# A change to a kernel

A Trainium2 kernel in raw Bass. Each change is traced through the code before it is run; then its result is given, and at the end why.

## The inputs

From the reference program:

~~~python
kernel_name = 'mk_audio_tower_d1_tok_audfeat512_r4_913191'
~~~

The reference program's inputs, by name, type and shape:

~~~text
x: float32 [16, 32, 750]
L0_tok_W_ve: float32 [128, 32]
L0_tok_b_ve: float32 [128]
L0_tok_W_lin: float32 [128, 128]
L0_tok_b_lin: float32 [128]
L0_attn_wq: float32 [128, 128]
L0_attn_bq: float32 [128]
L0_attn_wk: float32 [128, 128]
L0_attn_bk: float32 [128]
L0_attn_wv: float32 [128, 128]
L0_attn_bv: float32 [128]
L0_attn_wg: float32 [128, 128]
L0_attn_bg: float32 [128]
L0_ffn_Wr: float32 [128, 8]
L0_ffn_W1: float32 [8, 128, 512]
L0_ffn_b1: float32 [8, 512]
L0_ffn_W2: float32 [8, 512, 128]
L0_ffn_b2: float32 [8, 128]
~~~

## The kernel

This version passes the check below. Parts that the changes do not touch are left out, as marked.

~~~python
from contextlib import ExitStack
import numpy as np
import concourse.bass as bass
from concourse import mybir
F32 = mybir.dt.float32
BF16 = mybir.dt.bfloat16
I32 = mybir.dt.int32
U32 = mybir.dt.uint32
ALU = mybir.AluOpType
ACT = mybir.ActivationFunctionType
AX_X = mybir.AxisListType.X
B, CH, T, D = 16, 32, 750, 128
H, DH = 8, 16
C = 125
NC = T // C
HALF = NC // 2
N = B * T
E, F, CAP = 8, 512, 1024
# ... lines 19 to 53 left out
        own, after, before = 0 <= n < B, n + 1 < B, n >= 1
# ... lines 55 to 76 left out
AT = {u: k for k, u in enumerate(ORDER)}
# ... lines 78 to 130 left out
    return np.ascontiguousarray(np.concatenate(cols, axis=1))
def program(nc, x, w1, b1, w2, b2, consts, bias_row, out):
# ... lines 133 to 138 left out
    with ExitStack() as ctx:
# ... lines 140 to 197 left out
        bank = [p1(f"bank{k}", [128, 512]) for k in range(BANKS)]
# ... lines 199 to 243 left out
        def half_of(k):
            return slice(k * HALF * C, (k + 1) * HALF * C)
# ... lines 246 to 297 left out
        def _(pe):
# ... lines 299 to 380 left out
            def norm_units(j):
# ... lines 382 to 385 left out
                for k in range(2):
                    ps = claim(f"n{k}", j)
                    pe.matmul(ps[:, 0:HALF * C], a_blk[:, :], smooth[:, j, half_of(k)], start=True,
# ... lines 389 to 396 left out
            def spread_units(j):
                pe.wait_ge(rstd_spread, j + 1)
                for k in range(2):
                    ps = claim(f"r{k}", j)
                    for c in range(HALF):
                        m = pe.transpose(ps[:, chunk(c)],
                                         rstd_wide[:, k * HALF + c, :, :].rearrange("p b c -> p (b c)"), ident[0:C, 0:C])
                    m.then_inc(filled[f"r{k}"], 1)
            def feature_units(it, k):
# ... lines 406 to 408 left out
                for name, w, at in (("q", 0, 0), ("k", 1, 64)):
                    ps = claim(f"{name}{k}", it)
                    pe.matmul(ps[:, 0:HALF * C], w_raw[at:at + CH + 2, w, :], e_in[slot][at:at + CH + 2, half_of(k)],
                              start=True, stop=True).then_inc(filled[f"{name}{k}"], 1)
            def gate_units(it):
                for k, at in enumerate((0, 64)):
                    ps = claim(f"g{k}", it)
                    pe.matmul(ps[:, 0:HALF * C], w_raw[at:at + CH + 2, 3, :],
                              e_in[it % PER_BLOCK][at:at + CH + 2, half_of(k)],
                              start=True, stop=True).then_inc(filled[f"g{k}"], 1)
            def token_units(it, name, w):
                ps = [claim(f"{name}{k}", it) for k in range(2)]
                for c in range(HALF):
                    for k, at in enumerate((0, 64)):
                        m = pe.matmul(ps[k][0:C, c * D:(c + 1) * D],
                                      e_in[it % PER_BLOCK][at:at + CH + 2, chunk(k * HALF + c)],
                                      w_raw[at:at + CH + 2, w, :], start=True, stop=True)
                        if c == HALF - 1:
# ... lines 427 to 438 left out
            def output_units(it):
                slot = it % PER_BLOCK
                pe.wait_ge(r_loaded[slot], (it // PER_BLOCK + 1) * 32)
                ps = [claim(f"o{k}", it) for k in range(2)]
                for c in range(HALF):
                    for k, at in enumerate((0, 64)):
                        pe.matmul(ps[k][0:C, c * (D + E):(c + 1) * (D + E)],
                                  r_in[slot][at:at + CH + 1, chunk(k * HALF + c)], h_w[at:at + CH + 1, :],
                                  start=(c == 0), stop=False, skip_group_check=True)
                pe.wait_ge(gated, pair_no(it, PAIRS - 1) + 1)
                for k in range(2):
                    for c in range(HALF):
                        m = pe.matmul(ps[k][0:C, c * (D + E):(c + 1) * (D + E)], attn[it % 2][:, chunk(k * HALF + c)],
                                      o_rhs[:, :], start=False, stop=True, skip_group_check=True)
                    m.then_inc(filled[f"o{k}"], 1)
            def fill(n):
                for k in range(n):
                    pe.matmul(ps_score[:, 3, :], const("centre"), const("projections"), start=True, stop=True)
            norm_units(0)
            variance_unit(0)
            projection_weights()
            spread_units(0)
            fill(2)
            pe.wait_ge(setup_act, 4)
            def step(n, own, after, before, last):
                if own is not None:
                    state_unit(own)
                    scores(own, 1)
                if after is not None:
                    feature_units(after, 0)
                    feature_units(after, 1)
                if n in SPREAD_AT:
                    spread_units(SPREAD_AT[n])
                if own is not None:
                    values(own, 0)
                    scores(own, 2)
                if before is not None:
                    output_units(before)
                if after is not None:
                    gate_units(after)
                if n in NORM_AT:
                    norm_units(NORM_AT[n])
                if own is None and after is not None:
                    fill(1)
                if own is not None:
                    values(own, 1)
                if after is not None:
                    token_units(after, "t", 1)
                    scores(after, 0)
                    token_units(after, "v", 2)
                if own is not None:
# ... lines 490 to 496 stand in the diff
            act.dma_start(xin[:, 0, :], x_rows[0:128, :]).then_inc(x_in[0], 16)
            for j in range(1, BLOCKS):
                act.dma_start(xin[:, j, :], x_rows[j * 128:(j + 1) * 128, :]).then_inc(x_in[j], 16)
            act.wait_ge(diff_done, 1)
            act.activation(root_table[:, :], keep9[:, 0:1], ACT.Sqrt)
            act.wait_ge(setup_pe, 1)
            act.activation(we_d[:, 0:CH], bank[1][:, 0:CH], ACT.Copy, scale=0.5 * ALPHA)
            act.activation(we_d[:, CH:CH + 1], bank[1][:, CH:CH + 1], ACT.Identity, bias=const("lin_bias"))
            act.copy(o_rhs[:, D:D + E], bank[2][:, 0:E]).then_inc(setup_act, 1)
            act.wait_ge(setup_pe, 2)
            act.copy(wec_d[:, :], bank[3][:, 0:CH + 1]).then_inc(setup_act, 1)
            act.wait_ge(setup_pe, 3)
            act.wait_ge(squares_set, 1)
            act.activation(a_twice[:, :], bank[0][:, 128:129], ACT.Copy, scale=2.0)
            act.activation(b_eps[:, :], bank[2][0:C, 0:1], ACT.Identity, bias=const("eps", C),
                           scale=1.0 / D).then_inc(setup_act, 1)
            act.wait_ge(setup_pe, 4)
            act.copy(h_w[0:CH + 1, :], ps_score[0:CH + 1, 0, 0:D + E])
            act.copy(h_w[64:64 + CH + 1, :], ps_score[64:64 + CH + 1, 0, 0:D + E])
            act.wait_ge(read["w"], 1)
            act.activation(root[:, :], var_tok[:, :, :].rearrange("p c b -> p (c b)"), ACT.Sqrt).then_inc(rooted, 1)
            act.wait_ge(setup_pe, 5)
            for at in (0, 64):
                i = act.copy(w_raw[at:at + CH + 1, :, :].rearrange("p k d -> p (k d)"), ps_score[at:at + CH + 1, 1, :])
            i.then_inc(setup_act, 1)
            def bank_of(unit, no):
                return bank[AT[(unit, no)] % BANKS]
            def high_scores(it, p):
                no = pair_no(it, p)
                act.wait_ge(high_scored, no + 1)
                if no >= 2:
                    act.wait_ge(valued, no - 1)
                act.copy(prob[no % 2][:, 2:4, :, :].rearrange("p g c i -> p g (c i)"),
                         ps_score[0:C, 2:4, 0:4 * C]).then_inc(high_copied, 1)
            def features(it):
                if it >= 2:
                    act.wait_ge(valued, (it - 1) * PAIRS)
                for k in range(2):
                    for name, kept in (("q", q), ("k", k_feat)):
                        act.wait_ge(filled[f"{name}{k}"], it + 1)
                        act.copy(kept[it % 2][:, half_of(k)], bank_of(f"{name}{k}", it)[:, 0:HALF * C]
                                 ).then_inc(read[f"{name}{k}"], 1)
                act.wait_ge(read["q0"], it + 1)
                act.wait_ge(read["q1"], it + 1)
                for parity in range(2):
                    i = act.activation(q_split[it % 2][:, parity, :], q[it % 2][:, :], ACT.Copy,
                                       scale=const("parity")[:, parity:parity + 1])
                i.then_inc(split_done, 1)
            def rows(it, k):
# ... lines 546 to 550 left out
                act.copy(row_sb[it % ROW_BUFS][:, k * HALF:(k + 1) * HALF, 0:D + E],
                         bank_of(f"o{k}", it)[0:C, 0:HALF * (D + E)].rearrange("p (c d) -> p c d", d=D + E)
                         ).then_inc(read[f"o{k}"], 1)
            def gates(it):
                if it >= 2:
                    act.wait_ge(gated, (it - 1) * PAIRS)
                for k in range(2):
                    act.wait_ge(filled[f"g{k}"], it + 1)
                    act.activation(gate[it % 2][:, half_of(k)], bank_of(f"g{k}", it)[:, 0:HALF * C],
                                   ACT.Silu).then_inc(read[f"g{k}"], 1)
            def values_out(it, k):
# ... lines 562 to 564 left out
                own_half = v_split[it % 2][:, k * HALF:(k + 1) * HALF, :].rearrange("p c (e y) -> p c e y", e=2)
                act.copy(own_half[:, :, :, 0:D].rearrange("p c e (g z) -> p c e g z", z=2 * DH)[:, :, :, :, 0:DH],
                         bank_of(f"v{k}", it)[0:C, 0:HALF * D].rearrange("p (c g e d) -> p c e g d", c=HALF, e=2, d=DH)
                         ).then_inc(read[f"v{k}"], 1)
            def keep_rstd(j):
# ... lines 570 to 572 left out
                for k in range(2):
                    act.wait_ge(normed, 2 * j + k + 1)
                    act.copy(rstd_rows[j % 2][:, half_of(k)], bank_of(f"r{k}", j)[:, 0:HALF * C]
                             ).then_inc(read[f"r{k}"], 1)
            def keep_logits(it):
                act.wait_ge(row_done, it + 1)
                act.copy(logits[:, :, it * E:(it + 1) * E], row_sb[it % ROW_BUFS][:, :, D:D + E]).then_inc(logits_kept, 1)
# ... lines 580 to 607 left out
        def _(pool):
# ... lines 609 to 618 left out
            def high_mask(it, p):
# ... lines 620 to 622 left out
                pool.tensor_tensor(scores, scores, const("mask", C)[:, H // 2 * C:].rearrange("p (g i) -> p g i", g=2)
                                   .unsqueeze(2).broadcast_to([C, 2, 2, 2 * C]), ALU.mult).then_inc(high_masked, 1)
# ... lines 625 to 636 left out
            def decay_gate(it):
                pool.wait_ge(read["g1"], it + 1)
                g = gate[it % 2][:, :].rearrange("p (c i) -> p c i", i=C)
                pool.tensor_tensor(g, g, const("gate_decay").unsqueeze(1).broadcast_to([D, NC, C]),
                                   ALU.mult).then_inc(gate_done, 1)
# ... lines 642 to 662 left out
        def _(dve):
# ... lines 664 to 669 left out
            def smooth_diff(j):
# ... lines 671 to 673 left out
                dve.tensor_tensor(diff[:, 1:T], xin[:, j, 1:T], xin[:, j, 0:T - 1], ALU.subtract).then_inc(diff_done, 1)
            def smooth_forward(j):
                dve.wait_ge(diff_done, 2 * j + 2)
                dve.tensor_scalar(last_diff[:, :], diff[:, T - 1:T], 1.0 / ALPHA, None, ALU.mult).then_inc(diff_done, 1)
                if j:
                    dve.wait_ge(smooth_done, j)
                dve.tensor_tensor_scan(fwd[:, :], keep9[:, :], diff[:, :], 0.0, ALU.mult, ALU.add).then_inc(fwd_done, 1)
            def smooth_backward(j):
                dve.wait_ge(diff_done, 2 * j + 3)
                dve.tensor_tensor_scan(bwd[:, ::-1], keep9[:, :], diff[:, ::-1], last_diff[:, 0:1], ALU.mult,
# ... lines 684 to 688 left out
            def norm_products(j):
# ... lines 690 to 695 left out
                for k in range(2):
                    dve.wait_ge(filled[f"n{k}"], j + 1)
                    dve.scalar_tensor_tensor(prod[:, half_of(k)], bank_of(f"n{k}", j)[:, 0:HALF * C], a_twice[:, 0:1],
                                             smooth[:, j, half_of(k)], ALU.add, ALU.mult).then_inc(read[f"n{k}"], 1)
# ... lines 700 to 704 left out
            def first_roots():
# ... lines 706 to 709 left out
                dve.scalar_tensor_tensor(root_step[:, 0, :], root_guess[:, :], -0.5, root_guess[:, :], ALU.mult,
                                         ALU.mult).then_inc(root_stepped, 1)
                dve.wait_ge(root_stepped, 2)
                dve.tensor_tensor(root_step[:, 1, :], root_step[:, 0, :], var, ALU.mult).then_inc(root_stepped, 1)
                dve.wait_ge(root_stepped, 3)
                dve.scalar_tensor_tensor(rstd_tok[:, :, :].rearrange("p c b -> p (c b)"), root_step[:, 1, :], 1.5,
                                         root_guess[:, :], ALU.add, ALU.mult).then_inc(rstd1_done, 1)
# ... lines 717 to 723 left out
            def norm_rows(j):
# ... lines 725 to 727 left out
                for k in range(2):
                    dve.wait_ge(filled[f"r{k}"], j + 1)
                    dve.tensor_tensor(s_norm[j % 2][:, half_of(k)], bank_of(f"r{k}", j)[:, 0:HALF * C],
                                      smooth[:, j, half_of(k)], ALU.mult).then_inc(normed, 1)
            def low_scores(it, p):
# ... lines 733 to 736 left out
                dve.tensor_tensor(prob[no % 2][:, 0:2, :, :],
                                  ps_score[0:C, 0:2, 0:4 * C].rearrange("p g (c i) -> p g c i", c=2),
                                  const("mask", C)[:, 0:H // 2 * C].rearrange("p (g i) -> p g i", g=2)
                                  .unsqueeze(2).broadcast_to([C, 2, 2, 2 * C]), ALU.mult).then_inc(low_masked, 1)
            def gated_out(it, p):
# ... lines 742 to 757 left out
                dve.tensor_tensor(attn[it % 2][:, pair(p)], o[:, 0:2 * C], gate[it % 2][:, pair(p)],
                                  ALU.mult).then_inc(gated, 1)
            def states(it):
# ... lines 761 to 764 left out
                dve.tensor_tensor(products[:, :, :],
                                  bank_of("s", it)[:, 0:(NC - 1) * 32].rearrange("p (m v) -> p v m", v=32),
                                  const("pair_decay").unsqueeze(2).broadcast_to([D, 32, NC - 1]),
                                  ALU.mult).then_inc(read["s"], 1)
                dve.wait_ge(read["s"], it + 1)
                dve.tensor_tensor_scan(state[:, :, :].rearrange("p v m -> p (v m)"), const("state_decay"),
                                       products[:, :, :].rearrange("p v m -> p (v m)"), 0.0, ALU.mult,
                                       ALU.add).then_inc(state_done, 1)
            def keys(it):
                if it:
                    dve.wait_ge(filled["s"], it)
                for k in range(2):
                    dve.wait_ge(filled[f"t{k}"], it + 1)
                    dve.tensor_tensor(k_tok[:, k * HALF:(k + 1) * HALF, :],
                                      bank_of(f"t{k}", it)[0:C, 0:HALF * D].rearrange("p (c d) -> p c d", d=D),
                                      const("k_decay", C).unsqueeze(1).broadcast_to([C, HALF, D]),
                                      ALU.mult).then_inc(read[f"t{k}"], 1)
            def norm_stats(it, k):
                src = row_sb[it % ROW_BUFS]
                dve.wait_ge(read[f"o{k}"], it + 1)
                for c in range(k * HALF, (k + 1) * HALF):
# ... lines 786 to 796 left out
            def finish_rows(it):
                row = row_sb[it % ROW_BUFS]
                dve.wait_ge(rstd2_done, it + 1)
                dve.scalar_tensor_tensor(row[:, :, MEAN_AT], moments2[:, :, 0], -1.0, row[:, :, RSTD_AT],
                                         ALU.mult, ALU.mult)
                dve.tensor_tensor(row[:, :, D:D + E], row[:, :, D:D + E],
                                  row[:, :, RSTD_AT].unsqueeze(2).broadcast_to([C, NC, E]), ALU.mult
# ... lines 804 to 809 left out
            dve.tensor_tensor(a_blk[:, :], bank[0][:, 0:128], const("same_item"), ALU.mult).then_inc(squares_set, 1)
# ... lines 811 to 814 left out
            first_roots()
            spread_rstd(0)
            norm_rows(0)
            smooth_backward(1)
            smooth_sum(1)
            def step(n, own, after, before, last):
                j = SMOOTH_AT.get(n)
                if own is not None:
                    states(own)
                    low_scores(own, 1)
                if n - 1 in SMOOTH_AT:
                    smooth_sum(SMOOTH_AT[n - 1])
                    norm_stats(last, 0)
                    norm_stats(last, 1)
                if last is not None:
                    norm_moments(last)
                if j:
                    smooth_diff(j)
                if n in SPREAD_AT:
                    norm_rows(SPREAD_AT[n])
                if own is not None:
                    gated_out(own, 0)
                    low_scores(own, 2)
                if last is not None:
                    finish_rows(last)
                if j:
                    smooth_forward(j)
                if n in NORM_AT:
                    norm_products(NORM_AT[n])
                if own is not None:
                    gated_out(own, 1)
                if after is not None:
                    keys(after)
                    low_scores(after, 0)
                if j:
                    smooth_backward(j)
                if before is not None and not j:
                    norm_stats(before, 0)
                    norm_stats(before, 1)
                if own is not None:
                    gated_out(own, 2)
                if n in POWER_AT:
                    spread_rstd(POWER_AT[n])
            all_steps(step)
        stage1.close()
        def s2(name, shape, dt=F32):
            return ctx.enter_context(nc.sbuf_tensor(name, shape, dt))
        lg_rows = s2("lg_rows", [128, T])
        scratch = s2("scratch", [128, T])
# ... lines 864 to 872 stand in the diff
        exp_sum = s2("exp_sum", [128, 1])
        exp_sums = s2("exp_sums", [128, E])
        inv_sum = s2("inv_sum", [128, E])
        low = s2("low", [128, 1])
        width = [s2(f"width{k}", [128, 1]) for k in range(2)]
        thresholds = [s2(f"thresholds{k}", [128, 3]) for k in range(2)]
        not_left = s2("not_left", [128, 4])
        counts = s2("counts", [128, 2])
        sign_sums = s2("sign_sums", [128, 2])
        passed = s2("passed", [128, 3])
        n_passed = s2("n_passed", [128, 1])
        sure = s2("sure", [128, T])
        band = s2("band", [128, T])
        offsets = s2("offsets", [128, 2])
        sure_rank = s2("sure_rank", [128, T])
        band_rank = s2("band_rank", [128, T])
        place = s2("place", [128, T])
        place_tok = s2("place_tok", [C, E, TILES], I32)
        block_int = s2("block_int", [C, E, TILES], I32)
        slot_int = s2("slot_int", [C, E, TILES], I32)
        block16 = s2("block16", [C, E, TILES], BF16)
        slot16 = s2("slot16", [C, E, TILES], BF16)
        slot_hot = [s2(f"slot_hot{k}", [C, RUNS, 128, RUN], BF16) for k in range(2)]
        block_hot = s2("block_hot", [C, RUNS, G, RUN], BF16)
        block_val = [s2(f"block_val{k}", [C, RUNS, 2 * G, RUN], BF16) for k in range(2)]
        carrier = s2("carrier", [1, 1])
        idx_tile = s2("idx_tile", [128, G])
        idx = [s2(f"idx{k}", [128, G], U32) for k in range(2)]
        idx_add = [s2(f"idx_add{k}", [128, G], U32) for k in range(2)]
        taken = [s2(f"taken{k}", [128, G, ROW]) for k in range(2)]
        takenN = s2("takenN", [128, G, D])
        takenT = s2("takenT", [D, CAP])
        hidden = s2("hidden", [128, FT, CAP])
        weight_exp = s2("weight_exp", [128, G])
        weight = s2("weight", [128, G])
        y_sum = s2("y_sum", [128, G, D])
        y = [s2(f"y{k}", [128, G, D]) for k in range(2)]
        w1_sb = [s2(f"w1_sb{k}", [D, F]) for k in range(2)]
        w2_sb = [s2(f"w2_sb{k}", [128, FT, D]) for k in range(2)]
        b1_sb = [s2(f"b1_sb{k}", [128, FT]) for k in range(2)]
        b2_sb = [s2(f"b2_sb{k}", [128, D]) for k in range(2)]
        banks = [psum(f"bank2_{k}", [128, 512]) for k in range(8)]
        ps_idx, ps_T, ps_H, ps_slot, ps_Y = banks[0], banks[1:3], banks[3:5], banks[5], banks[6:8]
        turned = sem("turned")
        lg_copied = sem("lg_copied")
        dve_step = sem("dve_step")
        ends_turned = sem("ends_turned")
        ends_done = sem("ends_done")
        ends_spread = sem("ends_spread")
# ... lines 922 to 954 left out
        y_ps = sem("y_ps")
        y_step = sem("y_step")
        y_done = sem("y_done")
        added = [sem(f"added{k}") for k in range(2)]
        weights_in = [sem(f"weights_in{k}") for k in range(2)]
        def final(it, last):
            return last and it.slot == 1
        def parts(it, last):
            if final(it, last):
                return (0, 4, ps_Y[0]), (4, 6, ps_Y[1]), (6, 8, ps_T[0])
            return (0, 4, ps_Y[0]), (4, 8, ps_Y[1])
        def all_experts(eng, step):
            step(item(0), False)
            step(item(1), False)
            with eng.Fori(1, E // 2 - 1) as i:
                step(Item(i * 2, i, 0), False)
                step(Item(i * 2 + 1, i, 1), False)
            step(item(E - 2), True)
            step(item(E - 1), True)
        @block.sync
        def _(sp):
            def load(it):
                one = bass.ds(it.no, 1)
                got = weights_in[it.slot]
                if not early(it, 2):
                    sp.wait_ge(hidden_done, 8 * (it.no - 1))
                sp.dma_start(w1_sb[it.slot][:, :], w1[one].rearrange("a d f -> (a d) f")).then_inc(got, 16)
                sp.dma_start(b1_sb[it.slot][:, :], b1[one].rearrange("a (p t) -> (a p) t", t=FT)).then_inc(got, 16)
                if not early(it, 2):
                    sp.wait_ge(y_ps, 2 * (it.no - 1))
                sp.dma_start(w2_sb[it.slot][:, :, :], w2[one].rearrange("a (p t) d -> (a p) t d", t=FT)).then_inc(got, 16)
                if not early(it, 2):
                    sp.wait_ge(y_done, 2 * (it.no - 1))
                sp.dma_start(b2_sb[it.slot][:, :], b2[one].broadcast_to([128, D])).then_inc(got, 16)
            sp.wait_ge(logits_kept, B)
            load(item(0))
            load(item(1))
            with sp.Fori(1, E // 2) as i:
                load(Item(i * 2, i, 0))
                load(Item(i * 2 + 1, i, 1))
        @block.tensor
        def _(pe):
            def keep_warm(n, to, width=512):
                for k in range(n):
                    pe.matmul(to[:, 0:width], const("centre"), const("projections")[:, 0:width], start=True, stop=True)
            pe.wait_ge(logits_kept, B)
            for c in range(NC):
                m = pe.transpose(banks[c // HALF][:, chunk(c % HALF)], logits[:, c, :], ident[0:C, 0:C])
# ... lines 1003 to 1016 stand in the diff
                    pe.wait_ge(thresholds_set, r + 1)
                    pe.matmul(banks[5][:, 0:3], const("same_expert"), const("sign_base"), start=True, stop=False,
                              skip_group_check=True)
                    keep_warm(5, banks[7], 128)
                    pe.wait_ge(counted_act, r + 1)
                    pe.matmul(banks[5][:, 1:3], const("same_expert"), sign_sums[:, :], start=False, stop=False,
                              skip_group_check=True)
                    pe.wait_ge(counted_dve, r + 1)
                    pe.matmul(banks[5][:, 0:2], const("same_twice"), counts[:, :], start=False, stop=True,
                              skip_group_check=True).then_inc(totals_done, 1)
                    keep_warm(2, banks[7], 128)
            keep_warm(6, banks[7])
            pe.wait_ge(rows_ranked, 1)
            pe.matmul(banks[4][:, 0:1], const("earlier_row"), sure_rank[:, T - 1:T], start=True, stop=True)
            pe.matmul(banks[4][:, 1:2], const("earlier_row"), band_rank[:, T - 1:T], start=True, stop=False,
                      skip_group_check=True)
            pe.matmul(banks[4][:, 1:2], const("same_expert"), sure_rank[:, T - 1:T], start=False, stop=True,
                      skip_group_check=True).then_inc(offsets_done, 1)
            keep_warm(3, banks[3])
            pe.wait_ge(place_done, 1)
            for c in range(NC):
                m = pe.transpose(banks[6 + c // 4][0:C, (c % 4) * 128:(c % 4 + 1) * 128], place[:, chunk(c)], ident)
                if c in (3, NC - 1):
                    m.then_inc(place_turned, 1)
            keep_warm(5, banks[3])
            def index(it):
                pe.wait_ge(idx_done, it.no)
                for t in range(TILES):
                    if t % (TILES // HOT_PARTS) == 0:
                        if early(it, 1) and t:
                            keep_warm(1, banks[3])
                        pe.wait_ge(hot_done, it.no * HOT_PARTS + t // (TILES // HOT_PARTS) + 1)
                    m = pe.matmul(ps_idx[:, 0:2 * G], slot_hot[it.slot][:, t // RUN, :, t % RUN],
                                  block_val[it.slot][:, t // RUN, :, t % RUN],
                                  start=(t == 0), stop=(t == TILES - 1))
                m.then_inc(idx_ps, 1)
            index(item(0))
            keep_warm(4, banks[3])
            pe.wait_ge(exp_sums_done, 1)
            pe.matmul(banks[4][:, 0:E], const("ones"), exp_sums[:, :], start=True, stop=True).then_inc(sums_spread, 1)
            keep_warm(8, banks[3])
            pe.wait_ge(inverse_done, 1)
            def step(it, last):
                def turn(k):
                    pe.wait_ge(taken_normed, it.no * 2 + k + 1)
                    pe.wait_ge(takenT_done, it.no * 2)
                    for g in range(4):
                        m = pe.transpose(ps_T[k][:, g * 128:(g + 1) * 128], takenN[:, 4 * k + g, :], ident)
                    m.then_inc(taken_turned, 1)
                turn(0)
                if not final(it, last):
                    index(Item(it.no + 1, it.pair + it.slot, 1 - it.slot))
                pe.wait_ge(weights_in[it.slot], it.pair * 64 + 64)
                def first_layer(k):
                    pe.wait_ge(takenT_done, it.no * 2 + k + 1)
                    for f in range(FT):
                        u = k * FT + f
                        pe.wait_ge(hidden_done, it.no * 8 + max(u - 1, 0))
                        pe.matmul(ps_H[u % 2][:, :], w1_sb[it.slot][:, f * 128:(f + 1) * 128],
                                  takenT[:, k * 512:(k + 1) * 512], start=True, stop=True).then_inc(hidden_ps, 1)
                def second_layer(lo, hi, ps):
                    pe.wait_ge(hidden_done, it.no * 8 + 4 + lo // 4 * 4)
                    pe.wait_ge(y_done, it.no * 2)
                    for g in range(lo, hi):
                        for f in range(FT):
                            m = pe.matmul(ps[:, (g - lo) * D:(g - lo + 1) * D], hidden[:, f, g * 128:(g + 1) * 128],
                                          w2_sb[it.slot][:, f, :], start=(f == 0), stop=(f == FT - 1),
                                          skip_group_check=True)
                    m.then_inc(y_ps, 1)
                first, *rest = parts(it, last)
                if not early(it, 1):
                    turn(1)
                first_layer(0)
                if early(it, 1):
                    turn(1)
                second_layer(*first)
                first_layer(1)
                for part in rest:
                    second_layer(*part)
# ... lines 1096 to 1101 stand in the diff
                    act.wait_ge(thresholds_set, r + 1)
                    act.activation(scratch_act[:, :], lg_rows[:, :], ACT.Sign, bias=thresholds[j % 2][:, 2:3], scale=-1.0,
                                   accum_out=sign_sums[:, 1:2])
                    act.activation(scratch_act_part[:, :], lg_rows[:, DVE_PART:T], ACT.Sign, bias=thresholds[j % 2][:, 1:2],
                                   scale=-1.0, accum_out=sign_sums[:, 0:1]).then_inc(counted_act, 1)
            act.wait_ge(top_done, 1)
            act.wait_ge(counted_act, ROUNDS)
            act.activation(scratch_act[:, :], lg_rows[:, :], ACT.Exp, bias=neg_top[:, 0:1],
                           accum_out=exp_sum[:, :]).then_inc(exp_done, 1)
            def normalise(it, k):
                act.wait_ge(taken_in[it.slot][k], it.pair * 64 + 64)
                act.wait_ge(taken_turned, it.no * 2)
                for g in range(4 * k, 4 * k + 4):
                    i = act.activation(takenN[:, g, :], taken[it.slot][:, g, 0:D], ACT.Identity,
                                       bias=taken[it.slot][:, g, MEAN_AT:MEAN_AT + 1],
                                       scale=taken[it.slot][:, g, RSTD_AT:RSTD_AT + 1])
                i.then_inc(taken_normed, 1)
            def weights_of(it, groups=slice(0, G)):
                for half in range(groups.start // 4, groups.stop // 4):
                    act.wait_ge(taken_in[it.slot][half], it.pair * 64 + 64)
                act.wait_ge(weight_done, it.no)
                act.activation(weight_exp[:, groups],
                               taken[it.slot][:, groups, bass.ds(it.no + D, 1)].rearrange("p g a -> p (g a)"),
                               ACT.Exp, bias=neg_top[:, bass.ds(it.no + 1, 1)]
                               ).then_inc(half_weights if groups.stop < G else weight_step, 1)
            def step(it, last):
                def copy_turned(k):
                    act.wait_ge(taken_turned, it.no * 2 + k + 1)
                    act.wait_ge(hidden_ps, it.no * 8)
                    act.copy(takenT[:, k * 512:(k + 1) * 512], ps_T[k][:, :]).then_inc(takenT_done, 1)
                def gelus(k):
                    for f in range(FT):
                        u = k * FT + f
                        act.wait_ge(hidden_ps, it.no * 8 + u + 1)
                        act.activation(hidden[:, f, k * 512:(k + 1) * 512], ps_H[u % 2][:, :], ACT.Gelu,
                                       bias=b1_sb[it.slot][:, f:f + 1]).then_inc(hidden_done, 1)
                if early(it, 1):
                    normalise(it, 0)
                copy_turned(0)
                if early(it, 1):
                    weights_of(it, slice(0, 4))
                act.wait_ge(weights_in[it.slot], it.pair * 64 + 64)
                act.wait_ge(y_ps, it.no * 2)
                if not early(it, 1):
                    copy_turned(1)
                gelus(0)
                if early(it, 1):
                    normalise(it, 1)
                    copy_turned(1)
                gelus(1)
                if early(it, 1):
                    weights_of(it, slice(4, G))
                if not final(it, last):
                    after = Item(it.no + 1, it.pair + it.slot, 1 - it.slot)
                    normalise(after, 0)
                    normalise(after, 1)
                    weights_of(after)
            all_experts(act, step)
        @block.gpsimd
        def _(pool):
            last_token = pool.to_reg(N - 1)
            def carry_waits(count):
                pool.wait_ge(carried, count)
                pool.tensor_tensor(carrier[:, :], const("ones")[0:1, 0:1], const("ones")[0:1, 0:1],
                                   ALU.mult).then_inc(carried, 1)
            def take(it):
                pool.wait_ge(idx_done, it.no + 1)
                if not early(it, 2):
                    pool.wait_ge(taken_normed, it.no * 2 - 2)
                    pool.wait_ge(weight_step, it.no - 1)
                carry_waits(0 if early(it, 1) else it.no * 3 - 2)
                for g in range(G):
                    pool.indirect_dma_start(
                        out=taken[it.slot][:, g, :], out_offset=None, in_=rows_dram[:, :],
                        in_offset=bass.IndirectOffsetOnAxis(ap=idx[it.slot][:, g:g + 1], axis=0),
                        bounds_check=last_token, oob_is_err=False).then_inc(taken_in[it.slot][g // 4], 16)
            for k in range(ROW_BUFS):
                pool.wait_ge(rows_out[k], 16 * len(range(k, B, ROW_BUFS)))
                pool.wait_ge(h2_out[k], 16 * len(range(k, B, ROW_BUFS)))
            take(item(0))
            def step(it, last):
                if not final(it, last):
                    after = Item(it.no + 1, it.pair + it.slot, 1 - it.slot)
                    take(after)
                for k, (lo, hi, _) in enumerate(parts(it, last)):
                    pool.wait_ge(y_done, it.no * 2 + k + 1)
                    if k == 0:
                        pool.wait_ge(added[1 - it.slot], (it.pair + it.slot) * 128)
                    carry_waits(it.no * 3 + k + (1 if final(it, last) else 2))
                    for g in range(lo, hi):
                        pool.indirect_dma_start(
                            out=out_rows[:, :], out_offset=bass.IndirectOffsetOnAxis(ap=idx_add[it.slot][:, g:g + 1], axis=0),
                            in_=y[it.slot][:, g, :], in_offset=None, bounds_check=last_token, oob_is_err=True,
                            compute_op=ALU.add).then_inc(added[it.slot], 16)
            all_experts(pool, step)
            for k in range(2):
                pool.wait_ge(added[k], E // 2 * 128)
# ... lines 1199 to 1229 stand in the diff
                                                low[:, 0:1].broadcast_to([128, 3]), ALU.mult, ALU.add)
            def tighten(k, step):
                dve.scalar_tensor_tensor(not_left[:, 0:3], passed[:, :], BIG, thresholds[k][:, :], ALU.mult,
# ... lines 1233 to 1242 stand in the diff
                    now, narrower = width[j % 2], width[1 - j % 2]
                    dve.wait_ge(thresholds_set, r + 1)
                    dve.tensor_scalar(scratch[:, :], lg_rows[:, :], thresholds[j % 2][:, 0:1], None, ALU.is_lt, ALU.add,
                                      accum_out=counts[:, 0:1])
                    dve.tensor_scalar(scratch_part[:, :], lg_rows[:, 0:DVE_PART], thresholds[j % 2][:, 1:2], None, ALU.is_lt,
                                      ALU.add, accum_out=counts[:, 1:2]).then_inc(counted_dve, 1)
                    dve.tensor_scalar(narrower[:, :], now[:, :], 0.25, None, ALU.mult)
                    tighten(1 - j % 2, r * 4 + 1).then_inc(round_step, 1)
                    dve.wait_ge(totals_done, r + 1)
                    dve.tensor_scalar(passed[:, :], banks[5][:, 0:3], float(2 * (N - CAP)), None, ALU.is_le, ALU.add,
                                      accum_out=n_passed[:, :]).then_inc(round_step, 1)
                    dve.wait_ge(round_step, r * 4 + 3)
                    dve.scalar_tensor_tensor(low[:, :], n_passed[:, :], now[:, 0:1], low[:, :], ALU.mult,
                                             ALU.add).then_inc(round_step, 1)
                    dve.wait_ge(round_step, r * 4 + 4)
                    next_thresholds(1 - j % 2, narrower).then_inc(thresholds_set, 1)
            tighten(1, ROUNDS * 4 + 1).then_inc(dve_step, 1)
            dve.wait_ge(dve_step, 8)
            dve.tensor_scalar(sure[:, :], lg_rows[:, :], not_left[:, 3:4], None, ALU.is_gt).then_inc(dve_step, 1)
            dve.wait_ge(dve_step, 9)
            dve.scalar_tensor_tensor(band[:, :], lg_rows[:, :], low[:, 0:1], sure[:, :], ALU.is_ge,
                                     ALU.subtract).then_inc(dve_step, 1)
            ones = const("ones")[:, 0:1].broadcast_to([128, T])
            dve.tensor_tensor_scan(sure_rank[:, :], ones, sure[:, :], 0.0, ALU.mult, ALU.add)
            dve.wait_ge(dve_step, 10)
            dve.tensor_tensor_scan(band_rank[:, :], ones, band[:, :], 0.0, ALU.mult, ALU.add).then_inc(rows_ranked, 1)
            dve.wait_ge(offsets_done, 1)
            dve.tensor_copy(offsets[:, :], banks[4][:, 0:2]).then_inc(dve_step, 1)
            dve.wait_ge(dve_step, 11)
            dve.scalar_tensor_tensor(sure_rank[:, :], sure_rank[:, :], offsets[:, 0:1], sure[:, :], ALU.add, ALU.mult)
            dve.scalar_tensor_tensor(band_rank[:, :], band_rank[:, :], offsets[:, 1:2], band[:, :], ALU.add,
                                     ALU.mult).then_inc(dve_step, 1)
            dve.wait_ge(dve_step, 12)
            dve.scalar_tensor_tensor(place[:, :], sure_rank[:, :], -1.0, band_rank[:, :], ALU.add,
                                     ALU.add).then_inc(place_done, 1)
            def split_places(lo, hi, step):
                for k, (first, last) in enumerate(((0, 4), (4, NC))):
                    dve.wait_ge(place_turned, k + 1)
                    dve.tensor_copy(place_tok[:, lo:hi, first * B:last * B],
                                    banks[6 + k][0:C, 0:(last - first) * 128].rearrange("p (t e) -> p e t", e=E)[:, lo:hi, :]
                                    ).then_inc(split_step, 1)
                mine = slice(lo, hi)
                dve.wait_ge(split_step, step + 2)
                dve.tensor_scalar(block_int[:, mine, :], place_tok[:, mine, :], 7, None, ALU.arith_shift_right)
                dve.tensor_scalar(slot_int[:, mine, :], place_tok[:, mine, :], 127, None,
                                  ALU.bitwise_and).then_inc(split_step, 1)
                dve.wait_ge(split_step, step + 3)
                dve.tensor_copy(block16[:, mine, :], block_int[:, mine, :])
                dve.tensor_copy(slot16[:, mine, :], slot_int[:, mine, :]).then_inc(split_step, 1)
# ... lines 1292 to 1297 left out
            def hot(it, ks=range(HOT_PARTS)):
# ... lines 1299 to 1305 left out
                if 0 in ks:
# ... lines 1307 to 1314 left out
                    dve.tensor_scalar(block_val[it.slot][:, :, 0:G, :], block_hot[:, :, :, :], const("partition", C), None,
                                      ALU.mult)
                    dve.tensor_tensor(block_val[it.slot][:, :, G:2 * G, :], block_hot[:, :, :, :],
                                      tile_nos.broadcast_to([C, RUNS, G, RUN]), ALU.mult)
# ... lines 1319 to 1325 left out
            def list_out(it):
                dve.wait_ge(idx_ps, it.no + 1)
                dve.tensor_scalar(idx_tile[:, :], ps_idx[:, G:2 * G], float(C), None, ALU.mult).then_inc(idx_step, 1)
# ... lines 1329 to 1339 left out
            dve.tensor_scalar(exp_sums[:, :], const("expert_of"), exp_sum[:, 0:1], None, ALU.mult).then_inc(exp_sums_done, 1)
            dve.wait_ge(sums_spread, 1)
            dve.reciprocal(inv_sum[:, :], banks[4][:, 0:E]).then_inc(inverse_done, 1)
            hot(item(1))
            def step(it, last):
# ... lines 1345 to 1349 left out
                def weights(groups):
                    return dve.tensor_scalar(weight[:, groups], weight_exp[:, groups], inv_sum[:, bass.ds(it.no, 1)], None,
                                             ALU.mult)
# ... lines 1353 to 1363 left out
                for k, (lo, hi, ps) in enumerate(parts(it, last)):
# ... lines 1365 to 1376 left out
                    dve.tensor_tensor(y[it.slot][:, lo:hi, :], y_sum[:, lo:hi, :],
                                      weight[:, lo:hi].unsqueeze(2).broadcast_to([128, hi - lo, D]), ALU.mult
# ... lines 1379 to 1404 left out
~~~

## The check

Each version is built for the chip and then run in the instruction-level simulator with its race detector on. The run must end, and the outputs must be finite and agree with the reference within bounds. A version can fail by a data race, a semaphore race, a deadlock, NaN or inf, wrong values, a read of memory that it has not written, or a refusal by the build. The simulator fills memory that was never written with NaN and refuses most reads of bytes that still belong to an earlier tile.

## Change 1, to the kernel above

~~~diff
--- before.py
+++ after.py
@@ -490,7 +490,7 @@
                     values(own, 2)
             all_steps(step)
             pe.wait_ge(high_copied, B * PAIRS)
-            for k in range(7):
+            for k in range(5):
                 pe.matmul(ps_score[:, 3, :], const("centre"), const("projections"), start=True, stop=True)
         @block.scalar
         def _(act):
@@ -864,9 +864,8 @@
         scratch_part = s2("scratch_part", [128, DVE_PART])
         scratch_act = s2("scratch_act", [128, T])
         scratch_act_part = s2("scratch_act_part", [128, T - DVE_PART])
-        row_ends = s2("row_ends", [128, 2])
+        row_ends = s2("row_ends", [128, 4])
         ends = s2("ends", [1, 2, E])
-        ends_all = s2("ends_all", [128, 2, E])
         ends_sel = s2("ends_sel", [128, 2, E])
         top_low = s2("top_low", [128, 2])
         neg_top = s2("neg_top", [128, 1 + E])
@@ -1003,14 +1002,15 @@
                 if c % HALF == HALF - 1:
                     m.then_inc(turned, 1)
             keep_warm(2, banks[7])
-            pe.wait_ge(dve_step, 2)
-            for k in range(2):
+            pe.wait_ge(dve_step, 4)
+            for k in range(4):
                 m = pe.transpose(banks[2][0:1, k * 128:(k + 1) * 128], row_ends[:, k:k + 1], ident)
             m.then_inc(ends_turned, 1)
+            keep_warm(2, banks[7], 128)
             pe.wait_ge(ends_done, 2)
             pe.matmul(banks[3][:, 0:2 * E], const("ones")[0:1, :], ends[:, :, :].rearrange("p k e -> p (k e)"),
                       start=True, stop=True).then_inc(ends_spread, 1)
-            keep_warm(1, banks[7])
+            keep_warm(5, banks[7], 128)
             with pe.Fori(0, ROUNDS // UNROLL) as i:
                 for j in range(UNROLL):
                     r = i * UNROLL + j
@@ -1096,6 +1096,10 @@
             all_experts(pe, step)
         @block.scalar
         def _(act):
+            for k in range(2):
+                act.wait_ge(turned, k + 1)
+                act.copy(lg_rows[:, k * HALF * C:(k + 1) * HALF * C], banks[k][:, 0:HALF * C]).then_inc(lg_copied, 1)
+            act.wait_ge(lg_copied, 2)
             with act.Fori(0, ROUNDS // UNROLL) as i:
                 for j in range(UNROLL):
                     r = i * UNROLL + j
@@ -1199,31 +1203,29 @@
         @block.vector
         def _(dve):
             dve.tensor_copy(numbers16[:, :], const("numbers"))
+            dve.memset(passed[:, :], 1.0)
+            dve.memset(thresholds[1][:, :], 0.0)
             for k in range(2):
                 dve.wait_ge(turned, k + 1)
-                dve.tensor_copy(lg_rows[:, k * HALF * C:(k + 1) * HALF * C], banks[k][:, 0:HALF * C]
-                                ).then_inc(lg_copied, 1)
-            dve.wait_ge(lg_copied, 2)
-            dve.tensor_reduce(row_ends[:, 0:1], lg_rows[:, :], AX_X, ALU.max).then_inc(dve_step, 1)
-            dve.tensor_reduce(row_ends[:, 1:2], lg_rows[:, :], AX_X, ALU.min).then_inc(dve_step, 1)
+                for m, op in enumerate((ALU.max, ALU.min)):
+                    dve.tensor_reduce(row_ends[:, 2 * m + k:2 * m + k + 1], banks[k][:, 0:HALF * C], AX_X, op
+                                      ).then_inc(dve_step, 1)
             dve.wait_ge(ends_turned, 1)
             for k, op in enumerate((ALU.max, ALU.min)):
-                dve.tensor_reduce(ends[:, k, :], banks[2][0:1, k * 128:(k + 1) * 128].rearrange("p (b e) -> p e b", e=E),
+                dve.tensor_reduce(ends[:, k, :], banks[2][0:1, k * 256:(k + 1) * 256].rearrange("p (c e) -> p e c", e=E),
                                   AX_X, op).then_inc(ends_done, 1)
             dve.wait_ge(ends_spread, 1)
-            dve.tensor_copy(ends_all[:, :, :].rearrange("p k e -> p (k e)"), banks[3][:, 0:2 * E]).then_inc(dve_step, 1)
-            dve.wait_ge(dve_step, 3)
-            dve.tensor_tensor(ends_sel[:, :, :], ends_all[:, :, :],
+            dve.tensor_tensor(ends_sel[:, :, :], banks[3][:, 0:2 * E].rearrange("p (k e) -> p k e", e=E),
                               const("expert_of").unsqueeze(1).broadcast_to([128, 2, E]), ALU.mult).then_inc(dve_step, 1)
-            dve.tensor_scalar(neg_top[:, 1:1 + E], ends_all[:, 0, :], -1.0, None, ALU.mult)
-            dve.wait_ge(dve_step, 4)
+            dve.tensor_scalar(neg_top[:, 1:1 + E], banks[3][:, 0:E], -1.0, None, ALU.mult)
+            dve.wait_ge(dve_step, 5)
             dve.tensor_reduce(top_low[:, :], ends_sel[:, :, :], AX_X, ALU.add).then_inc(dve_step, 1)
-            dve.wait_ge(dve_step, 5)
+            dve.wait_ge(dve_step, 6)
+            dve.tensor_copy(low[:, :], top_low[:, 1:2])
+            dve.tensor_scalar(width[0][:, :], top_low[:, 0:1], top_low[:, 1:2], 0.25, ALU.subtract, ALU.mult
+                              ).then_inc(dve_step, 1)
+            dve.tensor_copy(not_left[:, 3:4], top_low[:, 0:1])
             dve.tensor_scalar(neg_top[:, 0:1], top_low[:, 0:1], -1.0, None, ALU.mult).then_inc(top_done, 1)
-            dve.tensor_tensor(width[1][:, :], top_low[:, 0:1], top_low[:, 1:2], ALU.subtract).then_inc(dve_step, 1)
-            dve.tensor_copy(low[:, :], top_low[:, 1:2])
-            dve.wait_ge(dve_step, 6)
-            dve.tensor_scalar(width[0][:, :], width[1][:, :], 0.25, None, ALU.mult).then_inc(dve_step, 1)
             dve.wait_ge(dve_step, 7)
             def next_thresholds(k, w):
                 return dve.scalar_tensor_tensor(thresholds[k][:, :], const("k_of"), w[:, 0:1],
@@ -1233,10 +1235,8 @@
                                          ALU.add).then_inc(round_step, 1)
                 dve.wait_ge(round_step, step)
                 return dve.tensor_reduce(not_left[:, 3:4], not_left[:, :], AX_X, ALU.min)
-            dve.memset(passed[:, :], 1.0)
-            dve.memset(thresholds[1][:, :], 0.0)
-            dve.tensor_copy(not_left[:, 3:4], top_low[:, 0:1])
             next_thresholds(0, width[0]).then_inc(thresholds_set, 1)
+            dve.wait_ge(lg_copied, 2)
             with dve.Fori(0, ROUNDS // UNROLL) as i:
                 for j in range(UNROLL):
                     r = i * UNROLL + j
~~~

### Trace

1. The hunks in order.
 - PE tail of the first stage: 7 filler matmuls into `ps_score[:, 3, :]` become 5.
 - Allocation: `row_ends` goes from [128, 2] to [128, 4]; `ends_all` (2·8·4 = 64 bytes per partition) is removed.
 - PE second stage: the wait becomes `dve_step >= 4`, four transposes go into `banks[2][0:1, 0:512]`, two `keep_warm` of width 128 go to `banks[7]`, and five of width 128 replace one of 512.
 - Scalar: it now copies `banks[0]`, `banks[1]` into `lg_rows`, increments `lg_copied`, then waits for 2.
 - Vector: memsets move up; four reductions read `banks[k]` directly; `ends` reads 256 columns; `ends_sel` and `neg_top` read `banks[3]`; the `dve_step` numbers change; `width[0]` is one instruction.
 - Vector: the memsets and the `not_left` copy leave their old place; `dve.wait_ge(lg_copied, 2)` is added before the loop.

2. Fillers. Does the count 5 or 7 reach any semaphore? The matmuls carry no `then_inc`, and `pe.wait_ge(high_copied, B * PAIRS)` still stands before them. Nothing counts them. Closed.

3. `dve_step` arithmetic. Old increments: two row reductions (2), ends_all (3), ends_sel (4), top_low (5), width[1] (6), width[0] (7); the later wait is 7, and `tighten(1, ...)` makes 8.
 New increments: four reductions (4), ends_sel (5), top_low (6), width[0] (7). The waits are 4 on PE, then 5, 6, 7 on DVE. The following `dve.wait_ge(dve_step, 8)` still matches tighten's increment. All come from one engine in queue order, so each value has one meaning. Counts agree.

4. PSUM bank conflict. ScalarE now reads `banks[k][:, 0:HALF * C]` after `act.wait_ge(turned, k + 1)`, and VectorE reduces the same `banks[k][:, 0:HALF * C]` after `dve.wait_ge(turned, k + 1)`. Both waits are released by the same increment.
 For k = 0, `turned` reaches 1 after the transpose for c = 2. ACT starts its 375-column copy of banks[0]; DVE starts the max over the same 375 columns, all 128 partitions. No wait stands between them: `lg_copied` is consumed by ACT, and by DVE only before the loop, and ACT never waits for `dve_step`.
 Is that a collision? The Trainium skill's PSUM page states that any two different engines on one bank and quadrant at once raise `PSUM_COLLISION`, ScalarE-read with VectorE-read included, and that readers mostly get wrong data.
 Does the check see it? The task's race class names "a PSUM bank conflict among them", among accesses that nothing orders.
 Does the passing code ever let both engines read one bank unordered? Candidates: `bank[0]` in setup, read by ACT for `a_twice` after `squares_set`, which follows DVE's reading of `bank[0]`; that order is explicit. `rstd_rows` waits for `normed`, which follows DVE's read of the r bank. `values_out` reads v only. In `low_scores` and `high_scores` the `ps_score` groups are read by DVE (0:2) and ACT (2:4) as separate banks. `features` takes q and k, each read by ACT alone. In the printed passages, two readers of a bank are ordered, with a wait whose only purpose can be the bank. So the added pair departs from that discipline.

5. Is there any incidental ordering of the two? ACT's queue starts the second stage after its first-stage work, printed only in part; DVE starts after its own, plus `tensor_copy(numbers16)`, and two memsets. `turned` needs `logits_kept >= B`, whose last increment is ACT's `keep_logits`; so ACT is at or near the end of its first stage when PE transposes. DVE's last `dve_step` reductions could even be later, but nothing forces it. For k = 1 the same: ACT copies banks[1] on `turned >= 2`, while DVE after two reductions of banks[0] goes to banks[1]. No edge in either direction. Unordered on every schedule.

6. Rest of the new DVE chain. Row reductions: columns are 2m + k, so 0, 1 are max and 2, 3 min. PE transposes column k to `[0:1, k*128:(k+1)*128]`, so 0:256 holds max and 256:512 min; `banks[2]` has 512 columns, exactly one bank. DVE reads `[k*256:(k+1)*256]` as `(c e) -> p e c`, e = 8, c = 32. Row index runs as item·E + e, 16 items per half, hence both halves fold correctly.
 `ends` gets [1, 8] from [1, 8, 32]. Correct.

7. `banks[3]` as operand. `ends_sel` takes one PSUM input and a constant: legal. `neg_top[:, 1:1+E]` reads `banks[3][:, 0:E]`, the max half. Does PE overwrite banks[3] early? Its next write is `keep_warm(3, banks[3])` after `rows_ranked`, which DVE increments long after. Ordered through the same engine's later increment.
 The `neg_top` write has no increment of its own, as in the old text; ACT waits `top_done`, incremented later on DVE's queue.

8. `width[0]` now is (top − low)·0.25 with two [128,1] operands, `top_low[:, 1:2]` a pointer scalar of fp32 and 0.25 an immediate. Legal, value the same. `low` is copied before `width[0]` increments to 7, and `next_thresholds` waits 7, so `low` is covered in queue order.
 `not_left[:, 3:4]` follows `width[0]`; `tighten` reads it through the reduce only after `round_step` waits, when `top_done` on the same queue lies far back. `passed` and `thresholds[1]` memsets come before several `dve_step` waits. `thresholds[1]` is first used as scratch by `tighten(1, 1)` in round 0: written long before.

9. `lg_rows` handover. DVE waits `lg_copied >= 2` before the loop; ACT waits the same on itself before Sign reads. `lg_copied` has one incrementer now, ACT. Later DVE reads of `lg_rows` follow. PE `keep_warm` writes `banks[7]`, read by DVE only for `place`; unaffected.
 `stage1.close()` reuse: does ACT's write to `lg_rows` overlap stage-1 bytes still in use? DVE wrote the same bytes after the same `turned` before. Last first-stage readers are tied to `logits_kept` and rows_out; DVE's own first-stage instructions on such bytes could now be unfinished when ACT writes, but `logits_kept` reaches B only after `row_done`, which `finish_rows` for the last item presumably increments on DVE; the increment's line is left out.

10. Weighing. Counts, shapes, values and hand-over all close. What does not close is step 4: ACT copy and DVE reduce on banks[0] and again banks[1], released by one increment, no edge between. That is present on every schedule, and a race detector that treats PSUM by bank meets it at the first pair. The remaining doubt is whether two reads are counted; the Trainium skill says the hardware counts them. The forecast is a data race by PSUM bank conflict.

Verdict before the run: it fails with a data race (chance of passing: 22 in 100).

### Result

The version failed with a data race.

~~~text
PsumBankConflict: PSUM bank conflict (core 0): Activation READ(bank2_0) and the earlier DVE READ(bank2_0) both use PSUM bank 0, partitions 0-31, and nothing orders them: the earlier instruction is DVE instruction #464 and engine Activation is only synchronized with DVE instructions through #459.
Prior Instruction I-7074 : DVE TensorReduce out=[dt.float32@row_ends_set+2:[[4, 128], [1, 1]]] in=[dt.float32@bank2_0_set:[[512, 128], [1, 375]]] op=AluOpType.min axis=AxisListType.X  update:S[dve_step]++1
Current Instruction I-6458 : ACT TensorCopy wait:S[turned]>=1 out=[dt.float32@lg_rows_set:[[750, 128], [1, 375]]] in=[dt.float32@bank2_0_set:[[512, 128], [1, 375]]]  update:S[lg_copied]++1
~~~

## Trying a fix

Step 4 found this fault. The message pairs ACT's copy I-6458 of bank2_0, waiting on `turned` >= 1, with DVE's min reduction I-7074, #464; ACT knows DVE only through #459. A repair needs both banks ordered; banks[1] has the same slip. ACT goes second, since only the rounds need `lg_rows`.

~~~diff
--- before.py
+++ after.py
@@ -1099,4 +1099,5 @@
             for k in range(2):
                 act.wait_ge(turned, k + 1)
+                act.wait_ge(dve_step, 2 * k + 2)
                 act.copy(lg_rows[:, k * HALF * C:(k + 1) * HALF * C], banks[k][:, 0:HALF * C]).then_inc(lg_copied, 1)
             act.wait_ge(lg_copied, 2)
~~~

The reductions bring `dve_step` to 2 after banks[0] and 4 after banks[1], so each copy follows both reads of its bank. Later increments follow the counted ones in DVE's queue, and no DVE step before 4 needs ACT's copy, so no cycle forms. No space changes. The remaining risk is a hidden fault in the early memsets over first-stage bytes, whose earlier users are only partly printed; the run had passed them without a report. Chance of passing: 88 in 100.

The patched version passed the check.

The run confirms that the wait on `dve_step` removes the conflict on both banks, with no deadlock and no second fault; the patched version was not run on a chip. It cures the fault. It gives up the overlap of a bank's copy with that bank's reductions. "Only the rounds need `lg_rows`" is false: `sure`, `band` and the `ACT.Exp` activation read it too, after the rounds.

## Why change 1 failed

The rule is in the Trainium skill's PSUM page: two engines that access one bank and quadrant at once conflict, reads against reads included. Before the change VectorE alone read these banks here, first copying them and then reducing `lg_rows`.

On a chip, by that page, an overlap raises `PSUM_COLLISION` and colliding readers mostly get wrong data. Whether the two overlap in a given execution is not run.

The trace in hindsight. The forecast was right, by the true cause. Steps 4 and 5 decided it, and the result settles step 10's doubt whether two reads are counted: they are. The banks[1] pair in step 5 has the same shape, though the message names the first bank alone; the patched version orders both.

The `dve_step` counts of step 3 and the column counts of step 6 hold. Some side remarks are false, and none bears on the verdict. Step 9 says `banks[7]` is read by DVE "only for `place`", but `banks[7]` is also `ps_Y[1]`, which the VectorE loop over `parts(it, last)` takes as `ps`. Step 8 calls `thresholds[1]` "scratch" in `tighten(1, 1)`, but there it is an input added to `passed` times `BIG`, and the output is `not_left`.

Step 4's survey covers printed passages only, and step 9's `row_done` rests on a left-out line, which it marks. No second fault showed in the run of the patched version.

To carry over. When a change gives a second engine its own read of a PSUM bank, in a quadrant that the first engine also accesses, check that a wait or a chain of waits orders the two. One semaphore value that releases both does not order them by itself, and read against read still conflicts.
